# A change to a kernel

A Trainium2 kernel in raw Bass. Each change is traced through the code before it is run; then its result is given, and at the end why.

## The inputs

From the reference program:

~~~python
kernel_name = 'mk_lm_tower_d1_tok_ids1024_r4_5ba6ae'
~~~

The reference program's inputs, by name, type and shape:

~~~text
x: int32 [2, 1024]
L0_tok_codebook: float32 [2048, 256]
L0_tok_W1: float32 [256, 1024]
L0_tok_b1: float32 [1024]
L0_tok_W2: float32 [1024, 256]
L0_tok_b2: float32 [256]
L0_attn_Wz: float32 [2, 256, 256]
L0_attn_bz: float32 [2, 256]
L0_attn_Wh: float32 [2, 256, 256]
L0_attn_bh: float32 [2, 256]
L0_ffn_w1s: float32 [256, 1024]
L0_ffn_w2s: float32 [256, 1024]
L0_ffn_w3s: float32 [1024, 256]
L0_ffn_W1: float32 [8, 256, 1024]
L0_ffn_W2: float32 [8, 256, 1024]
L0_ffn_W3: float32 [8, 1024, 256]
L0_ffn_Wg: float32 [256, 8]
~~~

## The kernel

This version passes the check below. Parts that the changes do not touch are left out, as marked.

~~~python
from contextlib import ExitStack
import concourse.bass as bass
from concourse import mybir
P = 128
ALU = mybir.AluOpType
ACT = mybir.ActivationFunctionType
AX = mybir.AxisListType.X
F32 = mybir.dt.float32
F32R = mybir.dt.float32r
I32 = mybir.dt.int32
U16 = mybir.dt.uint16
EPS = 1e-5
H0 = 0.5
def build(nc, idx, codebook, tok_w1, tok_b1, tok_w2, tok_b2, gru_wz, gru_bz, gru_wh, gru_bh,
          w1s, w2s, w3s, ew1, ew2, ew3, wg, out):
    TILES = idx.shape[1]
    D = codebook.shape[1]
    KD = D // P
    HID = tok_w1.shape[2]
    HC = HID // P
    NB = 512
    BT = NB // P
    BLOCKS = TILES // BT
    LAYERS = gru_wz.shape[1]
    BATCH = 2
    SB = BLOCKS // BATCH
    EXPERTS = ew1.shape[0]
    XT = TILES + EXPERTS - 1
    LT = TILES + XT
    FRONT = TILES // 2
    PEELED = 4
    BACK = TILES - FRONT
    B0 = FRONT + XT
    SPLITS = EXPERTS + 2
    NH = HID // NB
    WCH = KD * HID
    PART = 3 * WCH
    SLOT = 2 * PART
    GW = LAYERS * KD * D
    x_sorted = nc.dram_tensor("x_sorted", [XT * P, D], F32, kind="Internal").ap()
    y_sorted = nc.dram_tensor("y_sorted", [XT * P, D], F32, kind="Internal").ap()
    with ExitStack() as ctx:
        place = [17 * 1024]
        def at(name, shape, dt, offset):
            return nc.alloc_sbuf_tensor_at(name, shape, dt, offset=offset)
        def region(kib):
            here = place[0]
            place[0] += kib * 1024
            return here
        def small(name, shape, dt=F32):
            size = 4
            for n in shape[1:]:
                size *= n
            here = place[0]
            place[0] += -(-size // 32) * 32
            return at(name, shape, dt, here)
        def sem(name):
            return ctx.enter_context(nc.semaphore(name))
# ... lines 59 to 64 left out
        K = 1024
# ... lines 66 to 73 left out
        RG = 3
        HF = 2
# ... lines 76 to 91 left out
        before = small("before", [P, P])
# ... lines 93 to 96 left out
        y_row = small("y_row", [P, D])
        zero_row = small("zero_row", [P, D])
# ... lines 99 to 111 left out
        TE = TILES * EXPERTS
# ... lines 113 to 123 left out
        over = small("over", [P, EXPERTS, TILES])
        tiles_e = small("tiles_e", [P, EXPERTS])
        tiles_upto = small("tiles_upto", [P, EXPERTS])
        first_row = small("first_row", [P, EXPERTS])
        shift = small("shift", [P, EXPERTS])
        base = small("base", [P, EXPERTS, TILES])
        place_te = small("place_te", [P, TILES, EXPERTS])
        pos_f = small("pos_f", [P, TILES])
        pos = small("pos", [P, TILES], I32)
        tile_no = small("tile_no", [P, XT, EXPERTS - 1])
        past = small("past", [P, XT, EXPERTS - 1])
        expert_f = small("expert_f", [P, XT])
        turns = small("turns", [P, B0], U16)
        fresh = small("fresh", [P, XT])
        up_banks = (0, 1, 2, 7)
        rec_banks = (3, 6)
        flip_banks = (4, 5)
        late_banks = (6, 7)
        state_banks = ((6, 7), (6, 7), (4, 5), (4, 5))
        ps = ctx.enter_context(nc.psum_tensor("ps", [P, 8, NB], F32))
        idx_land = sem("idx_land"); small_land = sem("small_land"); b_land = sem("b_land")
        stage_land = [sem(f"stage_land{c}") for c in range(3)]
        expert_land = [sem(f"expert_land{c}") for c in range(3)]
        q_land = [sem(f"q_land{b}") for b in range(BLOCKS)]
        zeroed = sem("zeroed"); zero_set = sem("zero_set")
        pool_const = sem("pool_const"); dve_const = sem("dve_const")
        w1_hi = sem("w1_hi"); w1_lo = sem("w1_lo"); w2_hi = sem("w2_hi"); w2_lo = sem("w2_lo"); gru_hi = sem("gru_hi"); gru_lo = sem("gru_lo")
        qT_ps = sem("qT_ps"); qT_hi = sem("qT_hi"); qT_lo = sem("qT_lo")
        h_ps = sem("h_ps"); h_gelu = sem("h_gelu"); h_hi = sem("h_hi"); h_lo = sem("h_lo")
        rec_ps = sem("rec_ps"); rec_done = sem("rec_done"); bn_done = sem("bn_done"); mv_done = sem("mv_done")
        veps_done = sem("veps_done"); rstd_done = sem("rstd_done"); xn_done = sem("xn_done")
        xT_ps = sem("xT_ps"); x1_hi = sem("x1_hi"); x1_lo = sem("x1_lo")
        k_ps = sem("k_ps"); p_ps = sem("p_ps"); gates = sem("gates"); gate_steps = sem("gate_steps")
        scanned = sem("scanned"); carried = sem("carried"); h0_hi = sem("h0_hi"); h0_lo = sem("h0_lo")
        h1T_ps = sem("h1T_ps"); state_rows = sem("state_rows"); res_done = sem("res_done"); bn2_done = sem("bn2_done"); mv2_done = sem("mv2_done")
        xn2_done = sem("xn2_done"); xl_ps = sem("xl_ps"); xl_act = sem("xl_act"); xl_dve = sem("xl_dve")
        logit_ps = sem("logit_ps"); logits_taken = sem("logits_taken"); onehot_done = sem("onehot_done"); rank_ps = sem("rank_ps"); onehot_steps = sem("onehot_steps")
# ... lines 161 to 168 left out
        def f32(ap):
            return ap.bitcast(F32)
        def mm3(pe, dst, lhs_hi, lhs_lo, rhs_hi, rhs_lo, start, stop):
            pe.matmul(dst, lhs_hi, rhs_hi, start=start, stop=False)
            pe.matmul(dst, lhs_hi, rhs_lo, start=False, stop=False)
            return pe.matmul(dst, lhs_lo, rhs_hi, start=False, stop=stop)
        units = [(layer, b, hc) for layer in range(LAYERS) for b in range(BLOCKS) for hc in range(KD)]
        U0 = len(units) // LAYERS
        UNITS = len(units)
        def pair(u):
            return 2 * ((u - UNITS) % RG)
        last_unit = {(layer, b): u for u, (layer, b, hc) in enumerate(units)}
        finishes = [slice(0, FRONT // 2), slice(FRONT // 2, FRONT), slice(FRONT, TILES - 3), slice(TILES - 3, TILES - 2),
                    slice(TILES - 2, TILES - 1), slice(TILES - 1, TILES)]
        FLIP_AFTER = HC // 2 + 1
        block = ctx.enter_context(nc.Block())
        @block.sync
        def _(sp):
            sp.dma_start(idx_sb[:], idx).then_inc(idx_land, 16)
            sp.dma_start(stage[:, 0, :], tok_w1.rearrange("p k n -> p (k n)")).then_inc(stage_land[0], 16)
            sp.dma_start(b1[:], tok_b1).then_inc(small_land, 16)
            sp.dma_start(bz[:], gru_bz).then_inc(small_land, 16)
            sp.dma_start(bh[:], gru_bh).then_inc(small_land, 16)
            sp.dma_start(wgs[:], wg).then_inc(small_land, 16)
            sp.wait_ge(q_land[0], 16 * BT)
            sp.dma_start(b2r[:], tok_b2.to_broadcast([P, D])).then_inc(small_land, 16)
            sp.dma_start(stage[:, 1, :], tok_w2.rearrange("p k n -> p (k n)")).then_inc(stage_land[1], 16)
            sp.dma_start(stage[:, 2, 0:GW], gru_wz.rearrange("p l k n -> p (l k n)")).then_inc(stage_land[2], 16)
            sp.dma_start(stage[:, 2, GW:2 * GW], gru_wh.rearrange("p l k n -> p (l k n)")).then_inc(stage_land[2], 16)
            sp.wait_ge(zero_set, 1)
            sp.wait_ge(qT_ps, 1)
            with sp.Fori(0, XT) as j:
                sp.dma_start(x_sorted[bass.ds(j * P, P), :], zero_row[:]).then_inc(zeroed, 16)
            sp.wait_ge(w1_lo, 2)
            sp.dma_start(stage[:, 0, :], w1s).then_inc(stage_land[0], 16)
            sp.wait_ge(w2_lo, 1)
            sp.dma_start(stage[:, 1, :], w2s).then_inc(stage_land[1], 16)
            sp.wait_ge(gru_lo, 1)
            sp.dma_start(stage[:, 2, :], w3s).then_inc(stage_land[2], 16)
            for i in range(PEELED, FRONT):
                sp.wait_ge(xn2_done, i + 1)
                if i > PEELED:
                    sp.wait_ge(x_ps, i)
                sp.dma_start(x_row[:], xn2[:, i, :]).then_inc(x_land, 16)
            sp.wait_ge(scattered, 16 * TILES)
            for j in range(3):
                sp.wait_ge(x_ps, FRONT + j)
                sp.dma_start(x_row[:], x_sorted[j * P:(j + 1) * P, :]).then_inc(x_land, 16)
            with sp.Fori(3, XT) as j:
                sp.wait_ge(x_ps, j + FRONT)
                sp.dma_start(x_row[:], x_sorted[bass.ds(j * P, P), :]).then_inc(x_land, 16)
                sp.wait_ge(y_taken, j + (FRONT - 2))
                sp.dma_start(y_sorted[bass.ds(j * P - 3 * P, P), :], y_row[:]).then_inc(y_stored, 16)
            for k in range(3):
                sp.wait_ge(x_ps, B0 + k)
                sp.dma_start(x_row[:], xn2[:, FRONT + k, :]).then_inc(x_land, 16)
                j = XT - 3 + k
                sp.wait_ge(y_taken, FRONT + j + 1)
                sp.dma_start(y_sorted[j * P:(j + 1) * P, :], y_row[:]).then_inc(y_stored, 16)
            with sp.Fori(3, BACK) as k:
                sp.wait_ge(x_ps, k + B0)
                sp.dma_start(x_row[:], xn2[:, bass.ds(k + FRONT, 1), :].rearrange("p a d -> p (a d)")).then_inc(x_land, 16)
            out_v = out.rearrange("(t p) d -> p t d", p=P)
            for n, v in enumerate(finishes):
                sp.wait_ge(summed, n + 1)
                sp.dma_start(out_v[:, v, :], fetched[:, v, :]).then_inc(out_stored, 16)
            sp.wait_ge(out_stored, 16 * len(finishes))
        @block.gpsimd
        def _(pool):
            pool.memset(ident[:], 0.0).then_inc(pool_const, 1)
            pool.wait_ge(pool_const, 1)
            pool.affine_select(out=ident[:], in_=ident[:], compare_op=ALU.not_equal, fill=1.0, base=0,
                               pattern=[[-1, P]], channel_multiplier=1).then_inc(pool_const, 1)
            def gather(b):
                for i in range(BT):
                    pool.indirect_dma_start(
                        out=q[:, i, :], out_offset=None, in_=codebook,
                        in_offset=bass.IndirectOffsetOnAxis(ap=idx_sb[:, b * BT + i:b * BT + i + 1], axis=0),
                        bounds_check=codebook.shape[0] - 1, oob_is_err=True).then_inc(q_land[b], 16)
            pool.wait_ge(idx_land, 16)
            gather(0)
            pool.memset(zero_row[:], 0.0).then_inc(zero_set, 1)
            pool.memset(mhalf[:], -0.5).then_inc(pool_const, 1)
            pool.wait_ge(qT_ps, 2)
# ... lines 253 to 263 left out
            pool.iota(rank8[:], [[0, TILES], [-1, EXPERTS]], base=EXPERTS, channel_multiplier=0,
                      allow_small_or_imprecise_dtypes=True).then_inc(pool_const, 1)
            pool.iota(steps[:], [[0, EXPERTS], [P, TILES]], base=0, channel_multiplier=0,
                      allow_small_or_imprecise_dtypes=True).then_inc(pool_const, 1)
            pool.iota(tile_no[:], [[1, XT], [0, EXPERTS - 1]], base=0, channel_multiplier=0,
                      allow_small_or_imprecise_dtypes=True).then_inc(pool_const, 1)
            norms = [0]
            def rstd_of(done, need, half):
                n = norms[0]
                norms[0] += 1
                pool.wait_ge(done, need)
                if n == 0:
                    pool.wait_ge(pool_const, 3)
                else:
                    pool.wait_ge(rstd_done, n)
                pool.tensor_scalar(veps[:], mv[:, half * BT:(half + 1) * BT, 1], EPS, None, ALU.add).then_inc(veps_done, 1)
                pool.wait_ge(veps_done, n + 1)
                pool.tensor_tensor(rstd[:, n * BT:(n + 1) * BT], veps[:], mhalf[:], ALU.pow).then_inc(rstd_done, 1)
# ... lines 282 to 286 left out
            def split(s, slot):
                for c in range(3):
                    o = slot * SLOT + c * WCH
                    hi = w_slots[:, o:o + WCH]
                    if s == 0:
                        pool.wait_ge(stage_land[c], 32 if c < 2 else 48)
                    else:
                        pool.wait_ge(expert_land[c], 16 * s)
# ... lines 295 to 300 left out
            def load(e, c):
                src = (ew1, ew2, ew3)[c]
                if isinstance(e, int):
                    pool.dma_start(stage[:, c, :], src[e]).then_inc(expert_land[c], 16)
                else:
                    pool.dma_start(stage[:, c, :], src[bass.ds(e, 1)].rearrange("a p n -> p (a n)")).then_inc(expert_land[c], 16)
            split(0, 0)
            def residual(b):
                for m in range(b * BT // 2, (b + 1) * BT // 2):
                    v = slice(2 * m, 2 * m + 2)
                    pool.wait_ge(state_rows, m + 1)
                    pool.tensor_tensor(res[:, v, :], xn2[:, v, :], res[:, v, :], ALU.add).then_inc(res_done, 1)
            for b in range(BLOCKS):
                residual(b)
                rstd_of(mv2_done, (b + 1) * BT, b % 2)
            pool.wait_ge(xl_ps, 1)
            split(1, 1)
            pool.wait_ge(placed, 1)
            pool.wait_ge(zeroed, 16 * XT)
            for t in range(TILES):
                pool.indirect_dma_start(
                    out=x_sorted, out_offset=bass.IndirectOffsetOnAxis(ap=pos[:, t:t + 1], axis=0),
                    in_=xn2[:, t, :], in_offset=None,
                    bounds_check=XT * P - 1, oob_is_err=True).then_inc(scattered, 16)
            with pool.Fori(2, EXPERTS) as e:
                for c in range(3):
                    pool.wait_ge(split_lo, e * 3 + (c + 1))
                    pool.sem_inc(pool_turn, 1)
                    load(e, c)
            for c, src in enumerate((w1s, w2s, w3s)):
                pool.wait_ge(split_lo, EXPERTS * 3 + c + 1)
                pool.dma_start(stage[:, c, :], src).then_inc(expert_land[c], 16)
            pool.wait_ge(split_lo, 3 * SPLITS)
            pool.wait_ge(y_stored, 16 * XT)
            for t in range(TILES):
                pool.indirect_dma_start(
                    out=fetched[:, t, :], out_offset=None, in_=y_sorted,
                    in_offset=bass.IndirectOffsetOnAxis(ap=pos[:, t:t + 1], axis=0),
                    bounds_check=XT * P - 1, oob_is_err=True).then_inc(fetch_land, 16)
        @block.tensor
        def _(pe):
            def q_transposes(b):
                pe.wait_ge(q_land[b], 16 * BT)
                if b == 0:
                    pe.wait_ge(pool_const, 2)
                elif b == 1:
                    pe.wait_ge(qT_lo, 2)
                else:
                    pe.wait_ge(x1_lo, 2 * (b - 1))
                for k in range(KD):
                    for i in range(BT):
                        last = pe.transpose(ps[:, flip_banks[k], i * P:(i + 1) * P], q[:, i, k * P:(k + 1) * P], ident[:])
                    last.then_inc(qT_ps, 1)
            def mlp_up(b):
                pe.wait_ge(qT_lo, 2 * (b + 1))
                for h in range(HC):
# ... lines 357 to 361 left out
                    if n >= len(up_banks):
                        pe.wait_ge(h_lo, n - len(up_banks) + 1)
                    for k in range(KD):
                        cols = slice(h * P, (h + 1) * P)
                        last = mm3(pe, ps[:, up_banks[n % len(up_banks)], :], w1p[:, 0, k, cols], w1p[:, 1, k, cols],
                                   qTp[:, 0, k, :], qTp[:, 1, k, :], k == 0, k == KD - 1)
                    last.then_inc(h_ps, 1)
                    if b and h == FLIP_AFTER:
                        x_transposes(b - 1, flip_banks)
            def x_transposes(b, banks):
                pe.wait_ge(xn_done, BT * (b + 1))
                if banks == flip_banks:
                    pe.wait_ge(qT_lo, 2 * (b + 2))
                else:
                    pe.wait_ge(rec_done, TILES)
                for k in range(KD):
                    for i in range(BT):
                        last = pe.transpose(ps[:, banks[k], i * P:(i + 1) * P], xnb[:, i, k * P:(k + 1) * P], ident[:])
                    last.then_inc(xT_ps, 1)
            def mlp_down(b):
                if b == 0:
                    pe.wait_ge(w2_lo, 1)
                for i in range(BT):
# ... lines 385 to 387 left out
                    for h in range(HC):
# ... lines 389 to 391 left out
                        last = mm3(pe, ps[:, rec_banks[t % 2], 0:D], hTp[:, 0, h, cols], hTp[:, 1, h, cols],
                                   w2p[:, 0, h, :], w2p[:, 1, h, :], h == 0, h == HC - 1)
                    last.then_inc(rec_ps, 1)
            q_transposes(0)
            for b in range(BLOCKS):
# ... lines 397 to 400 left out
            def gru(u):
# ... lines 402 to 416 left out
                for g, done in enumerate((k_ps, p_ps)):
                    for k in range(KD):
                        w = slice(hc * P, (hc + 1) * P)
                        last = mm3(pe, ps[:, pair(u) + g, :], gruw[:, 0, g, layer, k, w], gruw[:, 1, g, layer, k, w],
                                   src(0, k), src(1, k), k == 0, k == KD - 1)
                    last.then_inc(done, 1)
                    if u == UNITS - 1 and g == 0:
                        pe.wait_ge(state_rows, BT // 2 + 1)
# ... lines 425 to 440 left out
            def row_transposes(i):
                peeled = isinstance(i, int) and i < PEELED
                if peeled:
                    pe.wait_ge(xn2_done, i + 1)
                else:
                    pe.wait_ge(x_land, 16 * i + 16 * (1 - PEELED))
                row = xn2[:, i, :] if peeled else x_row
                for k in range(KD):
                    last = pe.transpose(ps[:, 6, k * P:(k + 1) * P], row[:, k * P:(k + 1) * P], ident[:])
                last.then_inc(x_ps, 1)
            for u in range(len(units)):
                gru(u)
# ... lines 453 to 457 left out
            def x2_transposes(b):
                pe.wait_ge(xn2_done, (b + 1) * BT)
                if b % 2:
                    pe.wait_ge(xl_act, b)
                    pe.wait_ge(xl_dve, b)
                else:
                    pe.wait_ge(gT_lo, 2 + b)
                for i in range(BT):
                    for k in range(KD):
                        at_ = (i % 2) * D + k * P
                        last = pe.transpose(ps[:, 4 + i // 2, at_:at_ + P], xn2[:, b * BT + i, k * P:(k + 1) * P], ident[:])
                last.then_inc(xl_ps, 1)
            def router_logits(half):
                pe.wait_ge(xl_act, 2 * half + 2)
                pe.wait_ge(xl_dve, 2 * half + 2)
                for t in range(TILES // 2):
                    for k in range(KD):
                        last = pe.matmul(ps[:, 6, t * EXPERTS:(t + 1) * EXPERTS], xlT[:, half * TILES // 2 + t, k, :],
                                         wgs[:, k, :], start=(k == 0), stop=(k == KD - 1))
                last.then_inc(logit_ps, 1)
            def up_half(i, slot, n):
                for w, done in enumerate((a_ps, b_ps)):
                    for k in range(KD):
                        o = w * WCH + k * HID + n * NB
                        last = mm3(pe, ps[:, 2 * n + w, :], xTp[:, 0, k, :], xTp[:, 1, k, :],
                                   w_slots[:, bass.ds(slot + o, NB)], w_slots[:, bass.ds(slot + (o + PART), NB)],
                                   k == 0, k == KD - 1)
                    last.then_inc(done, 1)
            def up(i, slot):
                pe.wait_ge(xT_lo, i + 1)
                for n in range(NH):
                    up_half(i, slot, n)
            def down(i, slot):
                for c in range(HC):
                    if c % (HC // NH) == 0:
                        pe.wait_ge(gT_lo, 2 * i + 1 + c // (HC // NH))
                    o = 2 * WCH + c * D
                    last = mm3(pe, ps[:, 7, 0:D], gTp[:, 0, c, :], gTp[:, 1, c, :],
                               w_slots[:, bass.ds(slot + o, D)], w_slots[:, bass.ds(slot + (o + PART), D)],
                               c == 0, c == HC - 1)
                last.then_inc(tile_done, 1)
            def g_transposes(i):
                for n in range(NH):
                    pe.wait_ge(g_done, 2 * i + n + 1)
                    for c in range(HC // NH):
                        j = n * (HC // NH) + c
                        last = pe.transpose(ps[:, 4 + n, c * P:(c + 1) * P], g_buf[:, j * P:(j + 1) * P], ident[:])
                    last.then_inc(gT_ps, 1)
            pe.wait_ge(split_lo, 3)
            pe.wait_ge(small_land, 80)
            for i in range(PEELED):
# ... lines 509 to 518 left out
                else:
# ... lines 520 to 523 left out
                    pe.matmul(ps[:, 6, 0:TE], before[:], oh, start=True, stop=True)
                    pe.matmul(ps[:, 6, TE:2 * TE], ones[:], oh, start=True, stop=True).then_inc(rank_ps, 1)
                up_half(i, 0, 1)
                if i == 3:
# ... lines 528 to 535 left out
                if i:
                    if i >= 2:
                        pe.wait_ge(y_taken, i - 1)
                    down(i - 1, 0)
                if i == 0:
                    pe.wait_ge(state_rows, TILES // 2)
                elif i < 3:
                    pe.wait_ge(xl_act, 2 * i)
                    pe.wait_ge(xl_dve, 2 * i)
                g_transposes(i)
            with pe.Fori(PEELED, FRONT) as i:
                up(i, 0)
                row_transposes(i + 1)
                pe.wait_ge(y_taken, i - 1)
                down(i - 1, 0)
                g_transposes(i)
            pe.wait_ge(routed, 1)
            def split_of(i):
                return pe.value_load(turns[0:1, bass.ds(i, 1)], min_val=0, max_val=2 * SPLITS) >> 1
            with pe.Fori(FRONT, B0) as i:
                here = split_of(i)
                pe.wait_ge(split_lo, here * 3 + 2)
                up(i, (here & 1) * SLOT)
                before_ = split_of(i - 1)
                row_transposes(i + 1)
                pe.wait_ge(y_taken, i - 1)
                pe.wait_ge(split_lo, before_ * 3 + 3)
                down(i - 1, (before_ & 1) * SLOT)
                g_transposes(i)
            before_ = split_of(B0 - 1)
            pe.wait_ge(split_lo, 3 * SPLITS - 1)
            up(B0, SLOT)
            row_transposes(B0 + 1)
            pe.wait_ge(y_taken, B0 - 1)
            pe.wait_ge(split_lo, 3 * SPLITS)
            down(B0 - 1, (before_ & 1) * SLOT)
            g_transposes(B0)
            with pe.Fori(B0 + 1, LT - 1) as i:
                up(i, SLOT)
                row_transposes(i + 1)
                pe.wait_ge(y_taken, i - 1)
                down(i - 1, SLOT)
                g_transposes(i)
            up(LT - 1, SLOT)
            pe.wait_ge(y_taken, LT - 2)
            down(LT - 2, SLOT)
            g_transposes(LT - 1)
            pe.wait_ge(y_taken, LT - 1)
            down(LT - 1, SLOT)
        @block.scalar
        def _(act):
            w1v = stage[:, 0, :].rearrange("p (k n) -> p k n", k=KD)
            act.preload_act_table(ACT.Gelu_apprx_tanh)
            act.wait_ge(stage_land[0], 16)
            for h in range(2):
                cols = slice(h * NB, (h + 1) * NB)
                act.activation(w1p[:, 0, :, cols], w1v[:, :, cols], ACT.Copy).then_inc(w1_hi, 1)
            def q_hi(b):
                for k in range(KD):
                    act.wait_ge(qT_ps, 2 * b + k + 1)
                    act.activation(qTp[:, 0, k, :], ps[:, flip_banks[k], :], ACT.Copy).then_inc(qT_hi, 1)
            def x_hi(b, banks):
                for k in range(KD):
                    act.wait_ge(xT_ps, 2 * b + k + 1)
                    act.activation(x1hi[:, k, b * NB:(b + 1) * NB], ps[:, banks[k], :], ACT.Copy).then_inc(x1_hi, 1)
            q_hi(0)
            act.wait_ge(small_land, 80)
            for b in range(BLOCKS):
                for h in range(HC):
# ... lines 605 to 608 left out
                    act.wait_ge(h_gelu, n + 1)
                    act.activation(hTp[:, 0, h, :], ps[:, up_banks[n % len(up_banks)], :], ACT.Copy).then_inc(h_hi, 1)
                    if b and h == FLIP_AFTER:
                        x_hi(b - 1, flip_banks)
                if b + 1 < BLOCKS:
                    q_hi(b + 1)
            def state_hi(u):
                _, b, hc = units[u]
                act.wait_ge(scanned, u + 1)
                act.activation(h0p[:, 0, hc, b * NB:(b + 1) * NB], h_full[:, u % HF, :], ACT.Copy).then_inc(h0_hi, 1)
            def row_hi(i):
                act.wait_ge(x_ps, i + 1)
                act.activation(xTp[:, 0, :, :].rearrange("p k n -> p (k n)"), ps[:, 6, 0:D], ACT.Copy).then_inc(xT_hi, 1)
            def state_out(b):
                for m in range(BT // 2):
                    t = b * BT + 2 * m
                    act.wait_ge(h1T_ps, t // 2 + 1)
                    act.activation(xn2[:, t:t + 2, :].rearrange("p t d -> p (t d)"), ps[:, state_banks[b][m], :],
                                   ACT.Copy).then_inc(state_rows, 1)
# ... lines 628 to 648 left out
            def x2T(b):
                act.wait_ge(xl_ps, b + 1)
                act.activation(xlT[:, b * BT:b * BT + 2, :, :].rearrange("p t k n -> p (t k n)"), ps[:, 4, :],
                               ACT.Copy).then_inc(xl_act, 1)
            def tile(i, between=lambda c: None, last=False):
                for n in range(NH):
                    act.wait_ge(a_ps, 2 * i + n + 1)
                    act.activation(gelu_buf[:, n, :], ps[:, 2 * n, :], ACT.Gelu).then_inc(gelu_done, 1)
                    if n == 0:
                        between(0)
                if not last:
                    row_hi(i + 1)
                between(1)
                for n in range(NH):
                    act.wait_ge(gT_ps, 2 * i + n + 1)
                    act.activation(gTp[:, 0, n * BT:(n + 1) * BT, :].rearrange("p c n -> p (c n)"), ps[:, 4 + n, :],
                                   ACT.Copy).then_inc(gT_hi, 1)
                between(2)
            tile(0, lambda c: state_out(c + 2) if c < 2 else None)
            for i in (1, 2):
                tile(i, lambda c: x2T(2 * i - 2 + c) if c < 2 else None)
            with act.Fori(PEELED - 1, FRONT) as i:
                tile(i)
            act.wait_ge(routed, 1)
            with act.Fori(FRONT, B0) as i:
                turn = act.value_load(turns[0:1, bass.ds(i, 1)], min_val=0, max_val=2 * SPLITS)
                s = turn >> 1
                def next_hi(c):
                    with act.If((turn & 1) > 0):
                        act.wait_ge(expert_land[c], s * 16 + 16)
                        act.sem_inc(act_turn, 1)
                        act.activation(w_slots[:, bass.ds(((s + 1) & 1) * SLOT + c * WCH, WCH)], stage[:, c, :],
                                       ACT.Copy).then_inc(split_hi, 1)
                tile(i, next_hi)
            with act.Fori(B0, LT - 1) as i:
                tile(i)
            tile(LT - 1, last=True)
        @block.vector
        def _(dve):
            w1v = stage[:, 0, :].rearrange("p (k n) -> p k n", k=KD)
            for h in range(2):
                cols = slice(h * NB, (h + 1) * NB)
                dve.wait_ge(w1_hi, h + 1)
                dve.tensor_tensor(w1p[:, 1, :, cols], w1v[:, :, cols], f32(w1p[:, 0, :, cols]), ALU.subtract).then_inc(w1_lo, 1)
            def q_lo(b):
                for k in range(KD):
                    dve.wait_ge(qT_hi, 2 * b + k + 1)
                    dve.tensor_tensor(qTp[:, 1, k, :], ps[:, flip_banks[k], :], f32(qTp[:, 0, k, :]), ALU.subtract).then_inc(qT_lo, 1)
            def x_lo(b, banks):
                for k in range(KD):
                    cols = slice(b * NB, (b + 1) * NB)
                    dve.wait_ge(x1_hi, 2 * b + k + 1)
                    dve.tensor_tensor(x1lo[:, k, cols], ps[:, banks[k], :], f32(x1hi[:, k, cols]), ALU.subtract).then_inc(x1_lo, 1)
            def moments(source, n, half, waited, bn, mvs):
                i = n % BT
                dve.wait_ge(waited, n + 1)
                dve.bn_stats(stats[:, i, :], source).then_inc(bn, 1)
                dve.wait_ge(bn, n + 1)
                dve.bn_aggr(mv[:, half * BT + i, :], stats[:, i, :]).then_inc(mvs, 1)
            def normed(dst, source, n, half, i, done):
                m = half * BT + i
                return dve.tensor_scalar(dst, source, mv[:, m, 0:1], rstd[:, n * BT + i:n * BT + i + 1],
                                         ALU.subtract, ALU.mult).then_inc(done, 1)
            def x_norm(b, i):
                if i == 0:
                    dve.wait_ge(rstd_done, b + 1)
                    if b:
                        dve.wait_ge(xT_ps, 2 * b)
                normed(xnb[:, i, :], res[:, b * BT + i, :], b, b % 2, i, xn_done)
            q_lo(0)
            dve.wait_ge(small_land, 80)
            for b in range(BLOCKS):
                for h in range(HC):
# ... lines 722 to 724 left out
                    dve.wait_ge(h_hi, n + 1)
                    dve.tensor_tensor(hTp[:, 1, h, :], ps[:, up_banks[n % len(up_banks)], :], f32(hTp[:, 0, h, :]), ALU.subtract).then_inc(h_lo, 1)
                    if b and h == FLIP_AFTER:
                        x_lo(b - 1, flip_banks)
                if b + 1 < BLOCKS:
                    q_lo(b + 1)
                if b == 0:
                    dve.memset(ones[:], 1.0)
                    dve.tensor_scalar(nbz[:], bz[:], -1.0, None, ALU.mult)
                    dve.tensor_scalar(bh5[:], bh[:], 0.5, None, ALU.add).then_inc(dve_const, 1)
                for i in range(BT):
                    t = b * BT + i
                    dve.wait_ge(rec_ps, t + 1)
                    dve.tensor_tensor(res[:, t, :], ps[:, rec_banks[t % 2], 0:D], b2r[:], ALU.add).then_inc(rec_done, 1)
                    moments(res[:, t, :], t, b % 2, rec_done, bn_done, mv_done)
            for i in range(BT):
                x_norm(BLOCKS - 1, i)
            def x2_norm(b):
                dve.wait_ge(rstd_done, BLOCKS + b + 1)
                for i in range(BT):
                    normed(xn2[:, b * BT + i, :], res[:, b * BT + i, :], BLOCKS + b, b % 2, i, xn2_done)
            def x2_moments(b):
                for i in range(BT):
                    n = b * BT + i
                    dve.wait_ge(res_done, n // 2 + 1)
                    dve.bn_stats(stats[:, i, :], res[:, n, :]).then_inc(bn2_done, 1)
                for i in range(BT):
                    n = b * BT + i
                    dve.wait_ge(bn2_done, n + 1)
                    dve.bn_aggr(mv[:, b % 2 * BT + i, :], stats[:, i, :]).then_inc(mv2_done, 1)
            def state_lo(u):
                _, b, hc = units[u]
                cols = slice(b * NB, (b + 1) * NB)
                dve.wait_ge(h0_hi, u + 1)
                dve.tensor_tensor(h0p[:, 1, hc, cols], h_full[:, u % HF, :], f32(h0p[:, 0, hc, cols]),
                                  ALU.subtract).then_inc(h0_lo, 1)
            def row_lo(i):
                dve.wait_ge(xT_hi, i + 1)
                dve.tensor_tensor(xTp[:, 1, :, :].rearrange("p k n -> p (k n)"), ps[:, 6, 0:D],
                                  f32(xTp[:, 0, :, :].rearrange("p k n -> p (k n)")), ALU.subtract).then_inc(xT_lo, 1)
# ... lines 765 to 805 left out
            def x2T(b):
                dve.wait_ge(xl_ps, b + 1)
                dve.tensor_copy(xlT[:, b * BT + 2:(b + 1) * BT, :, :].rearrange("p t k n -> p (t k n)"), ps[:, 5, :]).then_inc(xl_dve, 1)
            steps_done = [0]
            def step(ins):
                steps_done[0] += 1
                ins.then_inc(router, 1)
                dve.wait_ge(router, steps_done[0])
            def over_experts(ap):
                return ap.unsqueeze(2).to_broadcast([P, TILES, EXPERTS])
            chosen = [0]
            def choose(ins):
                chosen[0] += 1
                ins.then_inc(onehot_steps, 1)
                dve.wait_ge(onehot_steps, chosen[0])
            def take_logits(half):
                v = slice(half * TILES // 2, (half + 1) * TILES // 2)
                dve.wait_ge(logit_ps, half + 1)
                dve.tensor_copy(logits[:, v, :].rearrange("p t e -> p (t e)"), ps[:, 6, 0:TE // 2]).then_inc(logits_taken, 1)
            def choose_experts():
                dve.wait_ge(pool_const, 8)
                dve.wait_ge(logits_taken, 2)
                choose(dve.tensor_reduce(best[:], logits[:], AX, ALU.max))
                choose(dve.tensor_tensor(score[:], logits[:], over_experts(best[:]), ALU.is_ge))
                choose(dve.tensor_tensor(score[:], score[:], rank8[:], ALU.mult))
                choose(dve.tensor_reduce(first[:], score[:], AX, ALU.max))
                dve.tensor_tensor(onehot[:], rank8[:], over_experts(first[:]), ALU.is_equal).then_inc(onehot_done, 1)
            def gated_half(i, n):
                dve.wait_ge(gelu_done, 2 * i + n + 1)
                dve.wait_ge(b_ps, 2 * i + n + 1)
                dve.tensor_tensor(g_buf[:, n * NB:(n + 1) * NB], ps[:, 2 * n + 1, :], gelu_buf[:, n, :],
                                  ALU.mult).then_inc(g_done, 1)
            def gated(i):
                for n in range(NH):
                    gated_half(i, n)
            def gated_lo(i):
                for n in range(NH):
                    half = slice(n * BT, (n + 1) * BT)
                    dve.wait_ge(gT_hi, 2 * i + n + 1)
                    dve.tensor_tensor(gTp[:, 1, half, :].rearrange("p c n -> p (c n)"), ps[:, 4 + n, :],
                                      f32(gTp[:, 0, half, :].rearrange("p c n -> p (c n)")), ALU.subtract).then_inc(gT_lo, 1)
            def add_shared(i, t):
                r = res[:, bass.ds(t, 1), :].rearrange("p a d -> p (a d)")
                dve.wait_ge(tile_done, i + 1)
                dve.tensor_tensor(r, ps[:, 7, 0:D], r, ALU.add).then_inc(y_taken, 1)
            x2_norm(1)
            for i in range(PEELED):
# ... lines 853 to 893 left out
            step(dve.tensor_tensor(place_te[:], ranks[:, 0, :].rearrange("p (t e) -> p t e", e=EXPERTS),
                                   base[:].rearrange("p e t -> p t e"), ALU.add))
            step(dve.tensor_tensor(place_te[:], place_te[:], onehot[:], ALU.mult))
            step(dve.tensor_reduce(pos_f[:], place_te[:], AX, ALU.add))
            dve.tensor_copy(pos[:], pos_f[:]).then_inc(placed, 1)
            upto_b = tiles_upto[:, 0:EXPERTS - 1].unsqueeze(1).to_broadcast([P, XT, EXPERTS - 1])
            step(dve.tensor_tensor(past[:], tile_no[:], upto_b, ALU.is_ge))
            step(dve.tensor_reduce(expert_f[:], past[:], AX, ALU.add))
            step(dve.memset(fresh[:, 0:1], 1.0))
            step(dve.tensor_tensor(fresh[:, 1:XT], expert_f[:, 1:XT], expert_f[:, 0:XT - 1], ALU.subtract))
            step(dve.tensor_scalar(expert_f[:], expert_f[:], 2.0, 2.0, ALU.mult, ALU.add))
            step(dve.memset(turns[:, 0:FRONT], 0))
            step(dve.tensor_tensor(turns[:, FRONT:B0], expert_f[:], fresh[:], ALU.add))
            dve.memset(stats[:, 0, 0:1], 0.0).then_inc(routed, 1)
            with dve.Fori(PEELED, FRONT) as i:
                gated(i)
                row_lo(i + 1)
                add_shared(i - 1, i - 1)
                gated_lo(i)
            def routed_tile(i, take_before):
                turn = dve.value_load(turns[0:1, bass.ds(i, 1)], min_val=0, max_val=2 * SPLITS)
                s = turn >> 1
                def next_lo(c):
                    with dve.If((turn & 1) > 0):
                        to = ((s + 1) & 1) * SLOT
                        dve.wait_ge(split_hi, s * 3 + (c + 4))
                        dve.tensor_tensor(w_slots[:, bass.ds(to + (PART + c * WCH), WCH)], stage[:, c, :],
                                          f32(w_slots[:, bass.ds(to + c * WCH, WCH)]), ALU.subtract).then_inc(split_lo, 1)
                gated_half(i, 0)
                next_lo(0)
                gated_half(i, 1)
                row_lo(i + 1)
                next_lo(1)
                take_before()
                gated_lo(i)
                next_lo(2)
            def take_routed(i, stored=None):
                dve.wait_ge(tile_done, i + 1)
                if stored is not None:
                    dve.wait_ge(y_stored, stored)
                dve.tensor_copy(y_row[:], ps[:, 7, 0:D]).then_inc(y_taken, 1)
            dve.wait_ge(routed, 1)
            routed_tile(FRONT, lambda: add_shared(FRONT - 1, FRONT - 1))
            routed_tile(FRONT + 1, lambda: take_routed(FRONT))
            with dve.Fori(FRONT + 2, B0) as i:
                routed_tile(i, lambda: take_routed(i - 1, 16 * i - 16 * (FRONT + 1)))
            gated(B0)
            row_lo(B0 + 1)
            take_routed(B0 - 1, 16 * (XT - 1))
            gated_lo(B0)
            def finish(n):
                v = finishes[n]
                dve.wait_ge(fetch_land, 16 * TILES)
                dve.wait_ge(y_taken, v.stop if v.stop <= FRONT else v.stop + XT)
                dve.tensor_tensor(fetched[:, v, :], fetched[:, v, :], res[:, v, :], ALU.add).then_inc(summed, 1)
            with dve.Fori(B0 + 1, LT - 2) as i:
                gated(i)
                row_lo(i + 1)
                add_shared(i - 1, i - (XT + 1))
                gated_lo(i)
            for i in (LT - 2, LT - 1):
                gated(i)
                if i < LT - 1:
                    row_lo(i + 1)
                add_shared(i - 1, i - 1 - XT)
                gated_lo(i)
                if i == LT - 2:
                    for n in range(3):
                        finish(n)
                finish(len(finishes) - 1 - LT + i)
            add_shared(LT - 1, TILES - 1)
            finish(len(finishes) - 1)
def kernel(x, L0_tok_codebook, L0_tok_W1, L0_tok_b1, L0_tok_W2, L0_tok_b2, L0_attn_Wz, L0_attn_bz, L0_attn_Wh,
           L0_attn_bh, L0_ffn_w1s, L0_ffn_w2s, L0_ffn_w3s, L0_ffn_W1, L0_ffn_W2, L0_ffn_W3, L0_ffn_Wg):
    import numpy as np
    import concourse.bacc as bacc
    from concourse import mybir as mb
    from concourse.bass_utils import run_bass_kernel_spmd
    def rows(a):
        a = np.asarray(a)
        k, n = a.shape[-2:]
        a = a.reshape(*a.shape[:-2], k // P, P, n)
        return np.swapaxes(a, -3, -2)
    def flat(a):
        a = rows(a)
        return a.reshape(*a.shape[:-2], -1)
    def column(a):
        return np.asarray(a).reshape(-1, P).T
    def gru(a):
        return rows(np.swapaxes(np.asarray(a), 1, 2)).transpose(1, 0, 2, 3)
    x = np.asarray(x)
    data = {
        "idx": x.reshape(-1, P).T,
        "codebook": np.asarray(L0_tok_codebook),
        "tok_w1": rows(L0_tok_W1), "tok_b1": column(L0_tok_b1),
        "tok_w2": rows(L0_tok_W2), "tok_b2": np.asarray(L0_tok_b2).reshape(1, -1),
        "gru_wz": gru(L0_attn_Wz), "gru_bz": column(L0_attn_bz),
        "gru_wh": gru(L0_attn_Wh), "gru_bh": column(L0_attn_bh),
        "w1s": flat(L0_ffn_w1s), "w2s": flat(L0_ffn_w2s), "w3s": flat(L0_ffn_w3s),
        "ew1": flat(L0_ffn_W1), "ew2": flat(L0_ffn_W2), "ew3": flat(L0_ffn_W3),
        "wg": rows(L0_ffn_Wg),
    }
    nc = bacc.Bacc("TRN2", target_bir_lowering=False, num_devices=1)
    arrays, args = {}, {}
    for name, a in data.items():
        a = np.ascontiguousarray(a)
        arrays[name + "_in"] = a
        args[name] = nc.dram_tensor(name + "_in", a.shape, mb.dt.from_np(a.dtype), kind="ExternalInput").ap()
    d = data["codebook"].shape[1]
    args["out"] = nc.dram_tensor("out_rows", (x.size, d), mb.dt.float32, kind="ExternalOutput").ap()
    build(nc, **args)
    r = run_bass_kernel_spmd(nc, [arrays], core_ids=[0])
    return r.results[0]["out_rows"].reshape(*x.shape, d)
~~~

## The check

Each version is built for the chip and then run in the instruction-level simulator with its race detector on. The run must end, and the outputs must be finite and agree with the reference within bounds. A version can fail by a data race, a semaphore race, a deadlock, NaN or inf, wrong values, a read of memory that it has not written, or a refusal by the build. The simulator fills memory that was never written with NaN and refuses most reads of bytes that still belong to an earlier tile. The race detector takes semaphore waits and drains, with what follows from them, as order. Queue order serves between TensorE's matmuls and transposes, except in the row-tile case below; on another engine it does not order a compute instruction's write after an earlier compute instruction's read, whatever the distance. It also counts as data races, when nothing orders them, two engines on one PSUM bank and 32-partition quadrant, reads included; two matmuls from different row tiles of one tiling mode into one bank and quadrant; and two Pool instructions in which different Q7 cores both read or both write the same 16 partitions, the cores being counted from each operand's start partition. A wait on an engine's compute instruction covers its earlier compute instructions. Most reads of SBUF or PSUM bytes last written under another tensor's name are refused, padding included.

## Change 1, to the kernel above

~~~diff
--- before.py
+++ after.py
@@ -26,11 +26,11 @@
     SB = BLOCKS // BATCH
     EXPERTS = ew1.shape[0]
     XT = TILES + EXPERTS - 1
-    LT = TILES + XT
     FRONT = TILES // 2
     PEELED = 4
     BACK = TILES - FRONT
-    B0 = FRONT + XT
+    SURE = FRONT + TILES
+    END = FRONT + XT
     SPLITS = EXPERTS + 2
     NH = HID // NB
     WCH = KD * HID
@@ -133,7 +133,7 @@
         tile_no = small("tile_no", [P, XT, EXPERTS - 1])
         past = small("past", [P, XT, EXPERTS - 1])
         expert_f = small("expert_f", [P, XT])
-        turns = small("turns", [P, B0], U16)
+        turns = small("turns", [P, END + 1], U16)
         fresh = small("fresh", [P, XT])
         up_banks = (0, 1, 2, 7)
         rec_banks = (3, 6)
@@ -145,7 +145,7 @@
         stage_land = [sem(f"stage_land{c}") for c in range(3)]
         expert_land = [sem(f"expert_land{c}") for c in range(3)]
         q_land = [sem(f"q_land{b}") for b in range(BLOCKS)]
-        zeroed = sem("zeroed"); zero_set = sem("zero_set")
+        zeroed = sem("zeroed"); y_zeroed = sem("y_zeroed"); zero_set = sem("zero_set")
         pool_const = sem("pool_const"); dve_const = sem("dve_const")
         w1_hi = sem("w1_hi"); w1_lo = sem("w1_lo"); w2_hi = sem("w2_hi"); w2_lo = sem("w2_lo"); gru_hi = sem("gru_hi"); gru_lo = sem("gru_lo")
         qT_ps = sem("qT_ps"); qT_hi = sem("qT_hi"); qT_lo = sem("qT_lo")
@@ -178,6 +178,9 @@
         def pair(u):
             return 2 * ((u - UNITS) % RG)
         last_unit = {(layer, b): u for u, (layer, b, hc) in enumerate(units)}
+        def back_of(engine):
+            engine.wait_ge(routed, 1)
+            return engine.value_load(turns[0:1, END:END + 1], min_val=0, max_val=END - SURE) + SURE
         finishes = [slice(0, FRONT // 2), slice(FRONT // 2, FRONT), slice(FRONT, TILES - 3), slice(TILES - 3, TILES - 2),
                     slice(TILES - 2, TILES - 1), slice(TILES - 1, TILES)]
         FLIP_AFTER = HC // 2 + 1
@@ -199,6 +202,8 @@
             sp.wait_ge(qT_ps, 1)
             with sp.Fori(0, XT) as j:
                 sp.dma_start(x_sorted[bass.ds(j * P, P), :], zero_row[:]).then_inc(zeroed, 16)
+            with sp.Fori(TILES, XT) as j:
+                sp.dma_start(y_sorted[bass.ds(j * P, P), :], zero_row[:]).then_inc(y_zeroed, 16)
             sp.wait_ge(w1_lo, 2)
             sp.dma_start(stage[:, 0, :], w1s).then_inc(stage_land[0], 16)
             sp.wait_ge(w2_lo, 1)
@@ -214,19 +219,25 @@
             for j in range(3):
                 sp.wait_ge(x_ps, FRONT + j)
                 sp.dma_start(x_row[:], x_sorted[j * P:(j + 1) * P, :]).then_inc(x_land, 16)
-            with sp.Fori(3, XT) as j:
+            sp.wait_ge(y_zeroed, 16 * (XT - TILES))
+            def sorted_rows(j):
                 sp.wait_ge(x_ps, j + FRONT)
                 sp.dma_start(x_row[:], x_sorted[bass.ds(j * P, P), :]).then_inc(x_land, 16)
                 sp.wait_ge(y_taken, j + (FRONT - 2))
                 sp.dma_start(y_sorted[bass.ds(j * P - 3 * P, P), :], y_row[:]).then_inc(y_stored, 16)
+            with sp.Fori(3, TILES) as j:
+                sorted_rows(j)
+            back = back_of(sp)
+            with sp.Fori(TILES, XT) as j:
+                with sp.If((back - FRONT - j) > 0):
+                    sorted_rows(j)
             for k in range(3):
-                sp.wait_ge(x_ps, B0 + k)
+                sp.wait_ge(x_ps, back + k)
                 sp.dma_start(x_row[:], xn2[:, FRONT + k, :]).then_inc(x_land, 16)
-                j = XT - 3 + k
-                sp.wait_ge(y_taken, FRONT + j + 1)
-                sp.dma_start(y_sorted[j * P:(j + 1) * P, :], y_row[:]).then_inc(y_stored, 16)
+                sp.wait_ge(y_taken, back + (k - 2))
+                sp.dma_start(y_sorted[bass.ds(back * P + (k - 3 - FRONT) * P, P), :], y_row[:]).then_inc(y_stored, 16)
             with sp.Fori(3, BACK) as k:
-                sp.wait_ge(x_ps, k + B0)
+                sp.wait_ge(x_ps, k + back)
                 sp.dma_start(x_row[:], xn2[:, bass.ds(k + FRONT, 1), :].rearrange("p a d -> p (a d)")).then_inc(x_land, 16)
             out_v = out.rearrange("(t p) d -> p t d", p=P)
             for n, v in enumerate(finishes):
@@ -322,6 +333,7 @@
                     out=x_sorted, out_offset=bass.IndirectOffsetOnAxis(ap=pos[:, t:t + 1], axis=0),
                     in_=xn2[:, t, :], in_offset=None,
                     bounds_check=XT * P - 1, oob_is_err=True).then_inc(scattered, 16)
+            back = back_of(pool)
             with pool.Fori(2, EXPERTS) as e:
                 for c in range(3):
                     pool.wait_ge(split_lo, e * 3 + (c + 1))
@@ -331,7 +343,8 @@
                 pool.wait_ge(split_lo, EXPERTS * 3 + c + 1)
                 pool.dma_start(stage[:, c, :], src).then_inc(expert_land[c], 16)
             pool.wait_ge(split_lo, 3 * SPLITS)
-            pool.wait_ge(y_stored, 16 * XT)
+            pool.wait_ge(y_stored, back * 16 - 16 * FRONT)
+            pool.sem_inc(pool_turn, 1)
             for t in range(TILES):
                 pool.indirect_dma_start(
                     out=fetched[:, t, :], out_offset=None, in_=y_sorted,
@@ -552,7 +565,7 @@
             pe.wait_ge(routed, 1)
             def split_of(i):
                 return pe.value_load(turns[0:1, bass.ds(i, 1)], min_val=0, max_val=2 * SPLITS) >> 1
-            with pe.Fori(FRONT, B0) as i:
+            def routed_tile(i):
                 here = split_of(i)
                 pe.wait_ge(split_lo, here * 3 + 2)
                 up(i, (here & 1) * SLOT)
@@ -562,26 +575,33 @@
                 pe.wait_ge(split_lo, before_ * 3 + 3)
                 down(i - 1, (before_ & 1) * SLOT)
                 g_transposes(i)
-            before_ = split_of(B0 - 1)
+            with pe.Fori(FRONT, SURE) as i:
+                routed_tile(i)
+            back = back_of(pe)
+            with pe.Fori(SURE, END) as i:
+                with pe.If((back - i) > 0):
+                    routed_tile(i)
             pe.wait_ge(split_lo, 3 * SPLITS - 1)
-            up(B0, SLOT)
-            row_transposes(B0 + 1)
-            pe.wait_ge(y_taken, B0 - 1)
+            up(back, SLOT)
+            row_transposes(back + 1)
+            pe.wait_ge(y_taken, back - 1)
             pe.wait_ge(split_lo, 3 * SPLITS)
-            down(B0 - 1, (before_ & 1) * SLOT)
-            g_transposes(B0)
-            with pe.Fori(B0 + 1, LT - 1) as i:
+            down(back - 1, EXPERTS % 2 * SLOT)
+            g_transposes(back)
+            with pe.Fori(1, BACK - 1) as k:
+                i = k + back
                 up(i, SLOT)
                 row_transposes(i + 1)
                 pe.wait_ge(y_taken, i - 1)
                 down(i - 1, SLOT)
                 g_transposes(i)
-            up(LT - 1, SLOT)
-            pe.wait_ge(y_taken, LT - 2)
-            down(LT - 2, SLOT)
-            g_transposes(LT - 1)
-            pe.wait_ge(y_taken, LT - 1)
-            down(LT - 1, SLOT)
+            i = back + (BACK - 1)
+            up(i, SLOT)
+            pe.wait_ge(y_taken, i - 1)
+            down(i - 1, SLOT)
+            g_transposes(i)
+            pe.wait_ge(y_taken, i)
+            down(i, SLOT)
         @block.scalar
         def _(act):
             w1v = stage[:, 0, :].rearrange("p (k n) -> p k n", k=KD)
@@ -670,7 +690,7 @@
             with act.Fori(PEELED - 1, FRONT) as i:
                 tile(i)
             act.wait_ge(routed, 1)
-            with act.Fori(FRONT, B0) as i:
+            def routed_tile(i):
                 turn = act.value_load(turns[0:1, bass.ds(i, 1)], min_val=0, max_val=2 * SPLITS)
                 s = turn >> 1
                 def next_hi(c):
@@ -680,9 +700,15 @@
                         act.activation(w_slots[:, bass.ds(((s + 1) & 1) * SLOT + c * WCH, WCH)], stage[:, c, :],
                                        ACT.Copy).then_inc(split_hi, 1)
                 tile(i, next_hi)
-            with act.Fori(B0, LT - 1) as i:
-                tile(i)
-            tile(LT - 1, last=True)
+            with act.Fori(FRONT, SURE) as i:
+                routed_tile(i)
+            back = back_of(act)
+            with act.Fori(SURE, END) as i:
+                with act.If((back - i) > 0):
+                    routed_tile(i)
+            with act.Fori(0, BACK - 1) as k:
+                tile(k + back)
+            tile(back + (BACK - 1), last=True)
         @block.vector
         def _(dve):
             w1v = stage[:, 0, :].rearrange("p (k n) -> p k n", k=KD)
@@ -903,7 +929,8 @@
             step(dve.tensor_tensor(fresh[:, 1:XT], expert_f[:, 1:XT], expert_f[:, 0:XT - 1], ALU.subtract))
             step(dve.tensor_scalar(expert_f[:], expert_f[:], 2.0, 2.0, ALU.mult, ALU.add))
             step(dve.memset(turns[:, 0:FRONT], 0))
-            step(dve.tensor_tensor(turns[:, FRONT:B0], expert_f[:], fresh[:], ALU.add))
+            step(dve.tensor_tensor(turns[:, FRONT:END], expert_f[:], fresh[:], ALU.add))
+            step(dve.tensor_scalar(turns[:, END:END + 1], tiles_upto[:, EXPERTS - 1:EXPERTS], -float(TILES), None, ALU.add))
             dve.memset(stats[:, 0, 0:1], 0.0).then_inc(routed, 1)
             with dve.Fori(PEELED, FRONT) as i:
                 gated(i)
@@ -935,33 +962,39 @@
             dve.wait_ge(routed, 1)
             routed_tile(FRONT, lambda: add_shared(FRONT - 1, FRONT - 1))
             routed_tile(FRONT + 1, lambda: take_routed(FRONT))
-            with dve.Fori(FRONT + 2, B0) as i:
+            with dve.Fori(FRONT + 2, SURE) as i:
                 routed_tile(i, lambda: take_routed(i - 1, 16 * i - 16 * (FRONT + 1)))
-            gated(B0)
-            row_lo(B0 + 1)
-            take_routed(B0 - 1, 16 * (XT - 1))
-            gated_lo(B0)
+            back = back_of(dve)
+            with dve.Fori(SURE, END) as i:
+                with dve.If((back - i) > 0):
+                    routed_tile(i, lambda: take_routed(i - 1, 16 * i - 16 * (FRONT + 1)))
+            gated(back)
+            row_lo(back + 1)
+            take_routed(back - 1, back * 16 - 16 * (FRONT + 1))
+            gated_lo(back)
             def finish(n):
                 v = finishes[n]
                 dve.wait_ge(fetch_land, 16 * TILES)
-                dve.wait_ge(y_taken, v.stop if v.stop <= FRONT else v.stop + XT)
+                dve.wait_ge(y_taken, v.stop if v.stop <= FRONT else back + (v.stop - FRONT))
                 dve.tensor_tensor(fetched[:, v, :], fetched[:, v, :], res[:, v, :], ALU.add).then_inc(summed, 1)
-            with dve.Fori(B0 + 1, LT - 2) as i:
+            with dve.Fori(1, BACK - 2) as k:
+                i = k + back
                 gated(i)
                 row_lo(i + 1)
-                add_shared(i - 1, i - (XT + 1))
+                add_shared(i - 1, k + (FRONT - 1))
                 gated_lo(i)
-            for i in (LT - 2, LT - 1):
+            for k in (BACK - 2, BACK - 1):
+                i = back + k
                 gated(i)
-                if i < LT - 1:
+                if k < BACK - 1:
                     row_lo(i + 1)
-                add_shared(i - 1, i - 1 - XT)
+                add_shared(i - 1, FRONT + k - 1)
                 gated_lo(i)
-                if i == LT - 2:
+                if k == BACK - 2:
                     for n in range(3):
                         finish(n)
-                finish(len(finishes) - 1 - LT + i)
-            add_shared(LT - 1, TILES - 1)
+                finish(len(finishes) - 1 - BACK + k)
+            add_shared(back + (BACK - 1), TILES - 1)
             finish(len(finishes) - 1)
 def kernel(x, L0_tok_codebook, L0_tok_W1, L0_tok_b1, L0_tok_W2, L0_tok_b2, L0_attn_Wz, L0_attn_bz, L0_attn_Wh,
            L0_attn_bh, L0_ffn_w1s, L0_ffn_w2s, L0_ffn_w3s, L0_ffn_W1, L0_ffn_W2, L0_ffn_W3, L0_ffn_Wg):
~~~

### Trace

1. The hunks, in order.
 - Constants: `LT` and `B0` go. `SURE = FRONT + TILES` and `END = FRONT + XT` come.
 - `turns` becomes `[P, END + 1]`; a semaphore `y_zeroed` is added.
 - `back_of` waits `routed` and loads `turns[0:1, END:END+1]`, plus `SURE`.
 - Sync: a loop zeroes `y_sorted` rows from `TILES` to `XT`; `sorted_rows` is split into a sure loop and an `If` loop; the tail uses `back`.
 - Pool: `back_of`, a register wait on `y_stored`, and `sem_inc(pool_turn, 1)`.
 - Tensor, scalar and vector: routed loops split at `SURE`; later tiles are counted from `back`.
 - Vector: a new write of `turns[:, END]`; `finish` waits on `back`.

2. Numbers. `state_banks` has four entries, one per block, so TILES = 16 and FRONT = BACK = 8. EXPERTS = 8 is suggested by `rank8` and is taken for the arithmetic. Then XT = 23, SURE = 24, END = 31, SPLITS = 10. The row of `turns` grows from 62 to 64 bytes, and both round to 64, so no address moves.

3. Is `back` right? `tiles_upto` is compared with `tile_no`, so it counts tiles inclusively; its last column is the total T. The lines that fill it are left out, but the tensor has EXPERTS columns. Sixteen full tiles of tokens need at least 16 sorted tiles, and at most 23. The stored value is T - 16, from 0 to 7, which matches `max_val=END - SURE`. So `back` = T + 8, from 24 to 31. The write is an fp32 column, an immediate -16.0 and a 16-bit output in SBUF, legal on VectorE. Its `step` waits before the memset that raises `routed`, so every load after `routed` sees the bytes. Column 31 starts at byte 62, a multiple of 2, as the Trainium skill's SBUF page asks for a 2-byte operand.

4. Does the sync queue hand over the right rows? Row r of `x_row` lands as increment r - 3 of `x_land`, and `row_transposes(r)` waits `16 * i + 16 * (1 - PEELED)`. For j = 3 the wait is `x_ps` 11 and row 11 is issued. For T = 20, j = 16 to 19 pass `back - FRONT - j > 0` as 4 to 1, and j = 20 gives 0 and is skipped. The tail then waits `x_ps` 28 and issues row 28, which is `xn2[:, 8]`. Last comes k = 7, row 35. TensorE asks for rows up to `back + 7` = 35, so both ends agree.

5. Stores. `sorted_rows(j)` stores row j - 3 after `y_taken` reaches j + 6. Row 0 at j = 3 needs 9, and tile 8 makes the ninth increment. In the tail with T = 20, k = 0, 1, 2 store rows 17, 18, 19 after 26, 27, 28. Tile 25 carries row 17 and raises 26. The largest `back` gives row 22, ending at 23 * P, inside the tensor. Stores total T, and Pool waits `back * 16 - 128` = 16T, an exact match.

6. Can a store meet the zeroing? The zeroing writes rows 16 to 22 with seven DMAs, total 112, from `zero_row`, after `zero_set`. The DMA page of the Trainium skill says only the full count means all landed and that placing both on the same queue is no substitute for the wait. `sp.wait_ge(y_zeroed, 16 * (XT - TILES))` waits for exactly 112 before the first store. The gather is behind it too, because every counted store was issued after that wait. The unstored rows therefore hold zeros rather than NaN.

7. Is `y_row` overwritten early? At tile i the vector engine waits `y_stored` 16 * (i - 9) before copying for tile i - 1. At i = 24 this is 240, fifteen stores, rows 0 to 14, and the copy is row 15. At `back` = 28 the wait is 304, nineteen stores, and the copy is row 19. Only one store is ever outstanding, so different increments cannot meet an intermediate wait.

8. Weights across the new exit. Split s sits in slot `s & 1`; the expert in tile order has s = e + 1. The last expert has s = 8, slot 0, and `EXPERTS % 2 * SLOT` is 0. Its first tile has the odd turn and makes split 9, the shared weights, in slot 1, as `up(back, SLOT)` reads. That first tile lies before `back` whenever the last expert has a token, even when it has one tile only. TensorE still waits 29 and then 30 of `split_lo`. Does an empty last expert break this? Only if it also had no tile: then T would end before its tile, split 9 would never be made, and the waits would hang. With some 2048 tokens spread over the experts an empty one needs a strongly skewed router; a middle expert without a tile would give `fresh` 2 and an even turn, which the kernel already could not serve. It stays a doubt here, because the lines that fill `tiles_upto` are left out.

9. TensorE, ScalarE and VectorE must agree on trips. All use `(back - i) > 0` on i = 24 to 30, so `back` = 24 gives none and 31 gives all seven. The difference can reach -6; a signed comparison skips it, and nothing printed suggests otherwise. Each engine then runs `back`, k = 1 to 6, and the last tile `back + 7`. ScalarE takes k = 0 to 6 and then the last. VectorE takes `back`, 1 to 5, 6 and 7. Counts are equal, so `a_ps`, `g_done`, `gT_ps` and `tile_done` close.

10. Bank 7 and the residual. `down(back - 1)` waits `y_taken` at `back - 1`, so the previous read of bank 7 is complete. In the loop `add_shared(i - 1, k + 7)` takes t = 8 at k = 1, which is tile `back`, and t = 12 at k = 5. The unrolled pair take t = 13 and 14, and the final call t = 15.

11. `finish`. At k = 6 `y_taken` is `back + 6`; the slices ending at 4, 8 and 13 need 4, 8 and `back + 5`. The index `6 - 1 - 8 + 6` is 3, ending at 14 and needing `back + 6`. At k = 7 index 4 needs `back + 7`, and the last needs `back + 8`. Each follows its add on the same queue with a wait.

12. Slot overwrite on ScalarE: `next_hi(2)` still follows `gT_ps` for tile i, which follows `down(i - 1)` on TensorE. Matmuls complete in program order, by the TensorE page of the Trainium skill, so the old weights are no longer read. The added `sem_inc(pool_turn, 1)` follows a register wait in the manner of the `load` loop, and no printed wait reads `pool_turn`.

13. Weighing. No fault is certain. The riskiest new access is the gather over `y_sorted` with fewer stores; it is closed by the wait `back * 16 - 16 * FRONT` and by `y_zeroed`. The remaining doubts are an empty last expert and the builder's handling of the extra registers. The forecast is a pass.

Verdict before the run: it passes the check (chance of passing: 79 in 100).

### Result

The version passed the check.

## Why change 1 passed

A near version was refused by the build:

~~~text
negative_wait: it waits on a semaphore against a negative constant, or a register that may be negative, for which a chip waits for ever: leave such a wait out: ['DVE_tmp_4790', 'PE_tmp_2762', 'PE_tmp_2767', 'PE_tmp_2773', 'PE_tmp_2855', 'Pool_tmp_581', 'SP_tmp_246', 'SP_tmp_262']
~~~

From that version to this one:

~~~diff
--- before.py
+++ after.py
@@ -146,5 +146,5 @@
         expert_land = [sem(f"expert_land{c}") for c in range(3)]
         q_land = [sem(f"q_land{b}") for b in range(BLOCKS)]
-        zeroed = sem("zeroed"); zero_set = sem("zero_set")
+        zeroed = sem("zeroed"); y_zeroed = sem("y_zeroed"); zero_set = sem("zero_set")
         pool_const = sem("pool_const"); dve_const = sem("dve_const")
         w1_hi = sem("w1_hi"); w1_lo = sem("w1_lo"); w2_hi = sem("w2_hi"); w2_lo = sem("w2_lo"); gru_hi = sem("gru_hi"); gru_lo = sem("gru_lo")
@@ -181,5 +181,5 @@
         def back_of(engine):
             engine.wait_ge(routed, 1)
-            return engine.value_load(turns[0:1, END:END + 1], min_val=SURE, max_val=END)
+            return engine.value_load(turns[0:1, END:END + 1], min_val=0, max_val=END - SURE) + SURE
         finishes = [slice(0, FRONT // 2), slice(FRONT // 2, FRONT), slice(FRONT, TILES - 3), slice(TILES - 3, TILES - 2),
                     slice(TILES - 2, TILES - 1), slice(TILES - 1, TILES)]
@@ -203,4 +203,6 @@
             with sp.Fori(0, XT) as j:
                 sp.dma_start(x_sorted[bass.ds(j * P, P), :], zero_row[:]).then_inc(zeroed, 16)
+            with sp.Fori(TILES, XT) as j:
+                sp.dma_start(y_sorted[bass.ds(j * P, P), :], zero_row[:]).then_inc(y_zeroed, 16)
             sp.wait_ge(w1_lo, 2)
             sp.dma_start(stage[:, 0, :], w1s).then_inc(stage_land[0], 16)
@@ -218,4 +220,5 @@
                 sp.wait_ge(x_ps, FRONT + j)
                 sp.dma_start(x_row[:], x_sorted[j * P:(j + 1) * P, :]).then_inc(x_land, 16)
+            sp.wait_ge(y_zeroed, 16 * (XT - TILES))
             def sorted_rows(j):
                 sp.wait_ge(x_ps, j + FRONT)
@@ -928,5 +931,5 @@
             step(dve.memset(turns[:, 0:FRONT], 0))
             step(dve.tensor_tensor(turns[:, FRONT:END], expert_f[:], fresh[:], ALU.add))
-            step(dve.tensor_scalar(turns[:, END:END + 1], tiles_upto[:, EXPERTS - 1:EXPERTS], float(FRONT), None, ALU.add))
+            step(dve.tensor_scalar(turns[:, END:END + 1], tiles_upto[:, EXPERTS - 1:EXPERTS], -float(TILES), None, ALU.add))
             dve.memset(stats[:, 0, 0:1], 0.0).then_inc(routed, 1)
             with dve.Fori(PEELED, FRONT) as i:
~~~

The change could most easily have broken in the waits that subtract from `back`. The message's rule is that a wait against a register that may be negative is refused. The near version loaded with `min_val=SURE, max_val=END` and used the value bare. This one loads `min_val=0, max_val=END - SURE` and adds `SURE` outside the load; `-float(TILES)` replaces `float(FRONT)` to match, so `back` has the same value.

The listed names fit a check that takes the loaded register as 0 or more and ignores `min_val` (likely; the message does not print the expressions). With `back` bounded only by 0, these targets can go negative:
- SP, two: `back + (k - 2)` at k = 0 and 1.
- Pool, one: `back * 16 - 16 * FRONT`.
- DVE, one: `back * 16 - 16 * (FRONT + 1)`.
- PE, four: `back - 1`, the `x_land` target 16 * back - 32, the `gT_lo` target 2 * back - 1, and in the k loop 16 * (k + back) - 32, which is -16 at k = 1.

That makes eight, engine by engine as named. With `+ SURE`, 24 under the trace's sizes, the least are 22, 256, 240, 23, 352, 47 and 368.

The near version also lacked the `y_sorted` zeroing; its message says nothing of that, and its effect is not run.

On a chip. No chip run of this version is shown, and a pass in the simulator leaves that open.

The trace in hindsight. The forecast was right. Steps 4 to 7 and 9 to 11 decided it by matching row, store and trip counts for a variable `back`. One detail of step 2 is false: `small` reserves 4 bytes per element whatever the dtype, so `turns` goes from 124 to 128 bytes and both round to 128, not 64; its conclusion that no address moves still holds. The trace recorded "plus `SURE`" and a 0 to 7 load range in steps 1 and 3 but never tested the sign of the register waits; step 13 left only "the builder's handling of the extra registers". The pass settles that doubt for this build. No hang from step 8's "empty last expert" showed on the tested input; whether that input had one is not shown, nor are the lines that decide whether it would have a tile. EXPERTS = 8 in step 2 was a guess, and step 3 rested on left-out lines that fill `tiles_upto`.

To carry over. When a loop bound becomes a loaded register, recompute each wait target that subtracts from it with the raw register at 0: here a constant added outside the load kept them positive, while a `min_val` on the load did not satisfy the builder.
